# A change to a kernel

A Trainium2 kernel in raw Bass. Each change is traced through the code before it is run; then its result is given, and at the end why.

## The inputs

The reference program's inputs, by name, type and shape:

~~~text
L0_attn_x: float32 [4, 512, 256]
L0_attn_W_K: float32 [16, 128, 256]
L0_attn_W_Q: float32 [16, 128, 256]
L0_attn_W_V: float32 [16, 128, 256]
L0_attn_W_O: float32 [256, 2048]
L0_ffn_down_w: float32 [256, 128]
L0_ffn_down_b: float32 [128]
L0_ffn_up_w: float32 [128, 256]
L0_ffn_up_b: float32 [256]
L0_ffn_router_w: float32 [256, 8]
L0_ffn_router_b: float32 [8]
L0_ffn_shared_w1: float32 [128, 128]
L0_ffn_shared_b1: float32 [128]
L0_ffn_shared_w2: float32 [128, 128]
L0_ffn_shared_b2: float32 [128]
L0_ffn_core_w: float32 [256, 256]
L0_ffn_core_b: float32 [256]
L0_ffn_e0_w1: float32 [128, 128]
L0_ffn_e0_b1: float32 [128]
L0_ffn_e0_w2: float32 [128, 128]
L0_ffn_e0_b2: float32 [128]
L0_ffn_e1_w1: float32 [128, 256]
L0_ffn_e1_b1: float32 [256]
L0_ffn_e1_w2: float32 [256, 128]
L0_ffn_e1_b2: float32 [128]
L0_ffn_e2_w1: float32 [128, 384]
L0_ffn_e2_b1: float32 [384]
L0_ffn_e2_w2: float32 [384, 128]
L0_ffn_e2_b2: float32 [128]
L0_ffn_e3_w1: float32 [128, 512]
L0_ffn_e3_b1: float32 [512]
L0_ffn_e3_w2: float32 [512, 128]
L0_ffn_e3_b2: float32 [128]
L0_ffn_e4_w1: float32 [128, 128]
L0_ffn_e4_b1: float32 [128]
L0_ffn_e4_w2: float32 [128, 128]
L0_ffn_e4_b2: float32 [128]
L0_ffn_e5_w1: float32 [128, 256]
L0_ffn_e5_b1: float32 [256]
L0_ffn_e5_w2: float32 [256, 128]
L0_ffn_e5_b2: float32 [128]
L0_ffn_e6_w1: float32 [128, 384]
L0_ffn_e6_b1: float32 [384]
L0_ffn_e6_w2: float32 [384, 128]
L0_ffn_e6_b2: float32 [128]
L0_ffn_e7_w1: float32 [128, 512]
L0_ffn_e7_b1: float32 [512]
L0_ffn_e7_w2: float32 [512, 128]
L0_ffn_e7_b2: float32 [128]
L0_c: float32 [4, 256]
L0_wmod: float32 [256, 1536]
~~~

## The kernel

This version passes the check below. Parts that the changes do not touch are left out, as marked.

~~~python
from contextlib import ExitStack
import concourse.bass as bass
from concourse import mybir
F32 = mybir.dt.float32
F32R = mybir.dt.float32r
U32 = mybir.dt.uint32
ALU = mybir.AluOpType
ACT = mybir.ActivationFunctionType
AX = mybir.AxisListType
B, S, D, H, DH = 4, 512, 256, 16, 128
NU = B * H
NG = 4
HID = [128, 256, 384, 512, 128, 256, 384, 512]
NC = sum(HID) // 128
ORDER = [3, 2, 0, 1, 4, 5, 6, 7]
PLACE = [n for n, e in enumerate(ORDER) for _ in range(HID[e] // 128)]
LAG = 4
FIRST_ACC = 6
ONE_PIECE = range(9, 62)
EULER = 2.718281828459045
WARM = 60, 14, 16, 4, 24
WIDE = 64
INV = 1.0 / float(DH) ** 0.5
BIG = 3.0e38
F_W1, F_DOWN, F_CORE, F_UP, F_SH1, F_SH2, F_RT = 0, 2560, 2816, 3328, 3584, 3712, 3840
G_CORE, G_UP = F_W1, F_W1 + 512
F_END = 3856
W2_END = NC * 128
C_ID, C_MASK, C_EXM, C_IOTA, C_COST, C_RB, C_END = 0, 128, 640, 800, 808, 809, 810
D_ONE, D_LO, D_SIGN, D_GROUP, D_END = 0, 128, 129, 130, 134
B_DOWN, B_SH1, B_B1, B_SH2, B_END = 0, 1, 2, 22, 23
P_OFF = [0, 128, 384, 768]
S_AT = [(1, 0), (2, 256), (1, 128), (0, 0)]
S_ORDER = [(1, [0, 2]), (0, [3]), (2, [1])]
T_BLK = [(0, 4), (4, 3), (8, 2), (7, 1)]
def unit(u):
    return u // 16, (u % 16) // 4, u % 4
def attention_plan():
    pre, mid, post = {}, {}, {}
    fill = {}
    def put(where, i, *events):
        where.setdefault(i, []).extend(events)
    put(post, 0, ("ms",))
    for b in (1, 2, 3):
        i = (0, 2, 6)[b - 1]
        if b == 1:
            put(mid, (i, 0), ("h", b, 0))
            put(mid, (i, 1), ("h", b, 1))
            continue
        fill[i] = [[("st", b, 0)], [("st", b, 1)], [("st", b, 2)], [("st", b, 3)]]
        fill[i + 1] = [[("nm", b, 0)], [("nm", b, 1)]]
        put(mid, (i + 2, 0), ("h", b, 0))
        put(mid, (i + 2, 1), ("h", b, 1))
    for n in range(4, 16):
        put(pre, 16 * (n // 4 - 1) + 5 + 2 * (n % 4), ("wh", n))
    for n in range(16, 20):
        put(pre, 34 + n, ("wh", n))
    for b in range(2):
        fill[54 + 4 * b] = [[("st", B + b, k)] for k in range(4)]
        fill[55 + 4 * b] = [[("nm", B + b, 0)], [("nm", B + b, 1)]]
        put(mid, (56 + 4 * b, 0), ("h2", b, 0))
        put(mid, (56 + 4 * b, 1), ("h2", b, 1))
    put(post, 20, ("rb",))
    put(post, 55, ("rw",))
    plan = [("mod0",)] + [("st", 0, k) for k in range(4)] + [
        ("bs",), ("silu",), ("nb", 0), ("nm", 0, 0), ("nm", 0, 1), ("w0",), ("hx", 0), ("mod", 0), ("mod", 1), ("hx", 1),
        ("h", 0, 0), ("h", 0, 1), ("wc", 1), ("wh", 0), ("wh", 1), ("ld", 3), ("q", 0), ("k", 0), ("wh", 2), ("ob",), ("ld", 4),
        ("S", 0), ("st", 1, 0), ("st", 1, 1), ("st", 1, 2), ("st", 1, 3),
        ("q", 1), ("ri", 0), ("k", 1), ("norm", 0), ("nb", 1), ("ty", 0), ("v", 0, 0), ("nm", 1, 0), ("nm", 1, 1),
        ("tr", 0), ("S", 1), ("q", 2), ("k", 2), ("ri", 1), ("norm", 1), ("ty", 1), ("v", 0, 1), ("pt", 0), ("mg",),
        ("wh", 3), ("tr", 1)]
    loads = {1: [5]}
    for i, events in pre.items():
        for ev in events:
            if ev[0] == "wh":
                loads.setdefault(i + 1, []).append(ev[1] + 2)
    for i in range(NU - 3):
        steps = list(fill.get(i, []))
        def add(*events):
            for ev in events:
                plan.append(ev)
                if steps and ev[0] in ("S", "q", "wo", "z", "v"):
                    plan.extend(steps.pop(0))
        add(("S", i + 2))
        add(*mid.get((i, 0), []))
        add(("q", i + 3), ("k", i + 3), ("ri", i + 2), ("norm", i + 2))
        plan += [("wh", 20), ("wh", 21), ("ld", 22)] if i == NU - 4 else []
        if i >= 2:
            add(("wo", i // 2 - 1, i % 2))
        add(("ty", i + 2))
        add(*mid.get((i, 1), []))
        add(("v", i // 2 + 1, i % 2), ("pt", i + 1))
        plan += [("lo", 3), ("mh",)] if i == 0 else []
        add(*(ev for ev in pre.get(i, []) if ev[0] != "wh"))
        add(("z", i), *(ev for ev in pre.get(i, []) if ev[0] == "wh"), ("tr", i + 2))
        plan += [("ld", n) for n in loads.get(i, [])]
        plan += [ev for group in steps for ev in group]
        plan += post.get(i, [])
    u = NU - 1
    plan += [("S", u), ("r", 0), ("r", 1), ("rs", 0, 1), ("rs", 0, 2), ("rs", 0, 3), ("pt", u - 1), ("wo", u // 2 - 2, 1), ("ex", u),
             ("v", u // 2, 1), ("ri", u), ("ra", 0), ("rs", 0, 4), ("rs", 0, 5), ("rs", 0, 6), ("wx", u // 2 - 2, 1),
             ("rs", 0, 7), ("dn", 0), ("z", u - 2), ("rs", 0, 8), ("b1",), ("rs", 0, 9), ("rs", 0, 10)]
    return plan + [("norm", u), ("z", u - 1), ("no2", u), ("ty", u), ("tr", u)]
def ffn_plan():
    last = NU // 2 - 1
    at = {}
    def put(t, j, *events):
        at.setdefault((t, j), []).extend(events)
    put(0, 0, ("rs", 0, 11), ("rs", 0, 12))
    put(0, 1, ("wo", last - 1, 0), ("rs", 0, 13), ("rs", 0, 14))
    put(0, 2, ("wo", last - 1, 1), ("rs", 0, 15))
    put(0, 3, ("rs", 0, 16), ("wt", 0), ("wl", 0), ("wl", 1), ("wl", 2))
    put(0, 4, ("pt", NU - 1), ("wx", last - 1, 0), ("wx", last - 1, 1))
    put(0, 8, ("z", NU - 1), ("wh", 22), ("st", 6, 0), ("st", 6, 1))
    put(0, 9, ("st", 6, 2), ("st", 6, 3))
    put(0, 10, ("wo", last, 0), ("nb", 6), ("nm", 6, 0))
    put(0, 11, ("wo", last, 1), ("wl", 3), ("nm", 6, 1), ("d0", 0), ("d0", 1), ("d0", 2))
    put(0, 12, ("dn", 1))
    put(0, 13, ("h2", 2, 0))
    put(0, 15, ("h2", 2, 1), ("st", 7, 0))
    put(0, 16, ("st", 7, 1), ("st", 7, 2))
    put(0, 17, ("st", 7, 3), ("dta", 0))
    put(0, 18, ("nb", 7), ("dta", 1))
    put(0, 19, ("nm", 7, 0), ("dta", 2))
    put(0, 20, ("nm", 7, 1))
    put(1, 0, ("dt",))
    put(1, 2, ("h2", 3, 0))
    put(1, 3, ("D", 1))
    put(1, 17, ("dn", 2))
    put(1, 5, ("h2", 3, 1))
    put(1, 6, ("hs", 0, 0), ("r", 2))
    put(1, 7, ("D", 0))
    put(1, 8, ("gx", 0, 0), ("hs", 0, 1), ("r", 3))
    put(1, 10, ("gx", 0, 1))
    put(1, 9, ("rs", 1, 1), ("rs", 1, 2), ("rs", 1, 3))
    put(1, 12, ("ra", 1))
    for k, j in enumerate((13, 13, 13, 13, 16, 16, 16, 17, 17, 18, 18, 19, 19), 4):
        put(1, j, ("rs", 1, k))
    put(1, 19, ("wt", 1))
    for t in range(1, B):
        first = t == 1
        put(t, 0, ("xb", t - 1))
        if not first:
            put(t, 3, ("D", t))
        put(t, 7 if first else 6, ("o", t - 1))
        put(t, 12 if first else 8, ("up", t - 1, 0))
        put(t, 14 if first else 9, ("up", t - 1, 1))
        put(t, 11 if first else 9, ("hs", t, 0))
        put(t, 15 if first else 11, ("gx", t, 0), ("hs", t, 1))
        put(t, 18 if first else 14, ("gx", t, 1))
        if t == 2:
            put(t, 17, ("dn", t + 1))
    put(B - 1, 4, ("xb", B - 1))
    put(B - 1, 10, ("gw", 0), ("gw", 1))
    put(B - 1, 13, ("gw", 2))
    chunks = B * (NC + 1)
    plan, later = [], []
    for n in range(chunks + LAG + 1):
        m = n - LAG
        if 0 <= m < chunks and EXP_OF(m) != EXP_OF(m + 1) and EXP_OF(m) != (0, 1) or m == FIRST_ACC:
            t, e = EXP_OF(m) if m != FIRST_ACC else (0, 1)
            plan.append(("acc", t, e))
            if e and 8 * t + e + 3 < 8 * B:
                later.append(8 * t + e + 3)
        while later and ("wt", later[0] // 16) in plan and ("wl", 3) in plan:
            plan.append(("wl", later.pop(0)))
        if n < chunks:
            plan.append(("w1", n))
        if LAG <= n < chunks + LAG:
            plan.append(("w2", m))
        plan += at.get(divmod(n, NC + 1), [])
    plan += [("ug", B - 1, 0), ("ug", B - 1, 1), ("o", B - 1), ("up", B - 1, 0), ("up", B - 1, 1)]
    return plan
def EXP_OF(n):
    t, j = divmod(n, NC + 1)
    return t, (0 if j == 0 else 1 + PLACE[j - 1])
MISC = {"h": True, "q": True, "k": True, "v": True, "z": True, "wo": False, "h2": True, "r": True,
        "dn": True, "up": False, "D": False, "mg": False, "ms": False, "dt": False}
BY_V = (22,)
CAST_BY_POOL = (1, 20, 21)
ACT_NM = ((0, 1), (1, 0), (1, 1), (6, 0), (6, 1), (7, 0), (7, 1))
NB_AT = {0: 1, 1: 2, 6: 3, 7: 4}
OWN = [("acc", B - 1, 8)]
def build(nc, x, ct, wmod, wat, wfa, wfb, cst, dcs, bcol, b2, ub, cb, out, scr, scw):
    attention = attention_plan()
    plan = attention + ffn_plan()
    use, rd, last_of, bank_no, used_before = {}, {}, {}, {}, {}
    for n, ev in enumerate(plan):
        if ev[0] in MISC:
            use[ev] = len(use)
            free = range(5 if n < len(attention) else 2)
            bank_no[ev] = min(free, key=lambda k: use[last_of[k]] if k in last_of else -1)
            used_before[ev] = last_of.get(bank_no[ev])
            last_of[bank_no[ev]] = ev
            if MISC[ev[0]]:
                rd[ev] = len(rd)
    accs = [ev for ev in plan if ev[0] in ("acc",)]
    acc_no = {ev[1:]: n for n, ev in enumerate(accs)}
    last_chunk = {}
    first_chunk = {}
    for n in range(B * (NC + 1)):
        last_chunk[EXP_OF(n)] = n
        first_chunk.setdefault(EXP_OF(n), n)
    with ExitStack() as ctx:
        def sb(name, cols, dt=F32, parts=128):
            return ctx.enter_context(nc.sbuf_tensor(name, [parts, cols], dt))
        def sem(name):
            return ctx.enter_context(nc.semaphore(name))
        hh, hl = sb("hh", 4096, F32R), sb("hl", 4096, F32R)
        W = [sb("W0", 8192, F32R), sb("W1", 8192, F32R)]
        X = sb("X", 4096)
        tmp = sb("tmp", 1024)
        fb = sb("fb", 1024)
        stage = sb("stage", 2048)
        cc = sb("cc", C_END)
        gab = sb("gab", 1024 + 1280)
        bc = sb("bc", B_END)
        bx = sb("bx", 128, parts=48)
        dc = sb("dc", D_END)
        oub = sb("oub", 256)
        modt = sb("modt", 32)
        sil = sb("sil", 16)
        silw = sb("silw", 2 * WIDE)
        mv = sb("mv", 8 + 24)
        rs = sb("rs", 16)
        sm = sb("sm", 4)
        nb = sb("nb", 4)
        ri = sb("ri", 4)
        small = sb("small", 40)
        rt = sb("rt", 256)
        ebase = sb("ebase", 8)
        rb, tt, wr = sb("rb", 256), sb("tt", 256), sb("wr", 32, F32R)
        wx, wT0 = sb("wx", 256, F32R), sb("wT0", 256, F32R)
        g0 = sb("g0", 20 + 160)
        Dz = sb("Dz", 128, mybir.dt.bfloat16)
        g0z = sb("g0z", 320, F32R)
        with ExitStack() as att:
            def sa(name, cols, dt=F32):
                return att.enter_context(nc.sbuf_tensor(name, [128, cols], dt))
            qk = sa("qk", 2048, F32R)
            PB = sa("PB", 1280)
            pt0 = sa("pth0", 1280, F32R), sa("ptl0", 1280, F32R)
            vh, v3 = zip(*((sa(f"vh{n}", 768, F32R), sa(f"v3{n}", 256)) for n in range(2)))
            vl = sa("vl0", 1024, F32R), sa("vl1", 1024, F32R)
            pt1 = sa("pth1", 1280, F32R), sa("ptl1", 1280, F32R)
            pth, ptl = [pt0[0], pt1[0]], [pt0[1], pt1[1]]
            zt = sa("zt", 2048, F32R)
        ur = sb("ur", 2048, F32R)
        Gr = sb("Gr", 4096, F32R)
        G4h = sb("G4h", 512, F32R)
        gob = sb("gob", 256)
        ol, oh = sb("ol", 512, F32R), sb("oh", 512, F32R)
        Dm, G4l = sb("Dm", 512, F32R), sb("G4l", 512, F32R)
        prod = sb("prod", 1024)
        gxh, gxl = sb("gxh", 2048, F32R), sb("gxl", 2048, F32R)
        wT = wT0, sb("wT1", 256, F32R)
        PS = [ctx.enter_context(nc.psum_tensor(f"S{n}", [128, 512], F32)) for n in range(3)]
        PT = [ctx.enter_context(nc.psum_tensor(f"T{n}", [128, 512], F32)) for n in range(2)]
        M = [ctx.enter_context(nc.psum_tensor(f"M{n}", [128, 512], F32)) for n in range(3)]
        HID_AT = PS + M[2:]
        ident = cc[:, C_ID:C_ID + 128]
        Yt = gab[:, 1024:2304]
        mask = cc[:, C_MASK:C_MASK + 512]
        s_x = [sem(f"s_x{b}") for b in range(B)]
        s_xh, s_nb = sem("s_xh"), sem("s_nb")
        s_ct, s_wm, s_wm2, s_c, s_b, s_bc, s_g, s_gb = (sem(n) for n in ("s_ct", "s_wm", "s_wm2", "s_c", "s_b", "s_bc", "s_g", "s_gb"))
        s_st = [sem("s_st0"), sem("s_st1")]
        s_wh, s_wl, s_wd, s_w1 = sem("s_wh"), sem("s_wl"), sem("s_wd"), sem("s_w1")
        s_sil, s_mod, s_mc, s_gr, s_gd = (sem(n) for n in ("s_sil", "s_mod", "s_mc", "s_gr", "s_gd"))
        mf, mh, me = sem("mf"), sem("mh"), sem("me")
        s_S, s_M, s_E, s_ty = (sem(n) for n in ("s_S", "s_M", "s_E", "s_ty"))
        s_pt = [sem("s_pt0"), sem("s_pt1")]
        s_ph, s_pl, s_pv = sem("s_ph"), sem("s_pl"), sem("s_pv")
        s_v, s_a, s_mh = sem("s_v"), sem("s_a"), sem("s_mh")
        s_ve, s_r0, s_xn = sem("s_ve"), sem("s_r0"), sem("s_xn")
        s_le, s_ra = sem("s_le"), sem("s_ra")
        s_f1, s_gh, s_gl, s_o, s_ac = (sem(n) for n in ("s_f1", "s_gh", "s_gl", "s_o", "s_ac"))
        s_y, s_hs, s_xg, s_xl = (sem(n) for n in ("s_y", "s_hs", "s_xg", "s_xl"))
        s_g0, s_gz, s_dt, s_dc = (sem(n) for n in ("s_g0", "s_gz", "s_dt", "s_dc"))
        s_z = sem("s_z")
        s_xb = sem("s_xb")
        s_id = sem("s_id")
        s_ri, s_P3, s_rt, s_st_ = sem("s_ri"), sem("s_P3"), sem("s_rt"), sem("s_st_")
        s_ob, s_d0, s_rb, s_dd, s_rw, s_wr, s_pc = (sem(n) for n in ("s_ob", "s_d0", "s_rb", "s_dd", "s_rw", "s_wr", "s_pc"))
        s_q0 = sem("s_q0")
        s_yq, s_ya, s_oa, s_up = (sem(n) for n in ("s_yq", "s_ya", "s_oa", "s_up"))
        s_st2, s_w0, s_w0h, s_w0l, s_h0 = (sem(n) for n in ("s_st2", "s_w0", "s_w0h", "s_w0l", "s_h0"))
        s_pa, s_oc = sem("s_pa"), sem("s_oc")
        s_gw, s_gwh, s_gwl = sem("s_gw"), sem("s_gwh"), sem("s_gwl")
        s_ws = [sem(f"s_ws{t}") for t in range(B)]
        s_wb = [sem(f"s_wb{n}") for n in range(4)]
        s_fin, s_out = sem("s_fin"), sem("s_out")
        def bank(ev):
            return (M + PT)[bank_no[ev]]
        def quarter(cx):
            return (PS[cx % 2] if cx % 2 else bank(("up", B - 1, cx // 2)))[:, 0:256] if cx < 3 else PS[0][:, 0:256]
        def hi_done(eng, n):
            if n in CAST_BY_POOL:
                eng.wait_ge(s_w1, 1 + CAST_BY_POOL.index(n))
            else:
                eng.wait_ge(s_wh, n + 1 - sum(m < n for m in CAST_BY_POOL))
        def lo_done(eng, n):
            if n in BY_V:
                eng.wait_ge(s_wd, 1 + BY_V.index(n))
            else:
                eng.wait_ge(s_wl, n + 1)
        def hT(b, k):
            s = slice(b * 1024 + k * 512, b * 1024 + k * 512 + 512)
            return hh[:, s], hl[:, s]
        def hTc(b, k, c):
            s = slice(b * 1024 + k * 512 + c * 128, b * 1024 + k * 512 + c * 128 + 128)
            return hh[:, s], hl[:, s]
        def wt(slot, at, n):
            return W[slot][:, at:at + n], W[slot][:, 4096 + at:4096 + at + n]
        def v_at(p, c2):
            s = slice(512 * c2, 512 + 256 * c2)
            return vh[p % 2][:, s], vl[p % 2][:, s]
        def z_half(u, c2):
            e = u % 2
            return 2 * e + c2 if u // 2 % 2 == 0 else e + 2 * c2
        def zs(u):
            if u == NU - 2:
                both = ur[:, 1024:2048].rearrange("p (s a n) -> p s a n", s=2, a=2)
                return both[:, :, 0], both[:, :, 1]
            n, m = z_half(u, 0), z_half(u, 1)
            both = zt[:].rearrange("p (s a n) -> p s a n", s=4, a=2)[:, n:m + 1:m - n]
            return both[:, :, 0], both[:, :, 1]
        def zc(u, c2, c):
            if u == NU - 2:
                o = 1024 + c2 * 512 + 128 * c
                return ur[:, o:o + 128], ur[:, o + 256:o + 384]
            o = z_half(u, c2) * 512 + 128 * c
            return zt[:, o:o + 128], zt[:, o + 256:o + 384]
        def P_blocks(i, j0, n):
            a = P_OFF[i] + 128 * j0
            return PB[:, a:a + 128 * n].rearrange("p (j s c) -> p j c s", s=32, c=4)
        def Y_blocks(k, n):
            return Yt.rearrange("p (c k r) -> p k c r", c=4, k=10)[:, k:k + 3 * n - 2:3]
        def turned(u, b):
            src = Yt[32 * b:32 * b + 32, :].rearrange("p (c n) -> p c n", c=4)
            return ptl[u % 2][:, 320 * b:320 * b + 320].bitcast(F32), src
        def pt_part(t, c):
            return t[:].rearrange("p (b n) -> p b n", b=4)[:, :, 0:224] if c == 0 else \
                t[:].rearrange("p (b n) -> p b n", b=4)[:, :, 256:320]
        def pt_block(t, j):
            k, n = T_BLK[j]
            return t[:].rearrange("p (b k r) -> p k b r", b=4, k=10)[:, k:k + n]
        def u_at(t):
            o = (t % 2) * 1024
            return ur[:, o:o + 512], ur[:, o + 512:o + 1024]
        def gx_at(t, k):
            o = (t % 2) * 1024 + k * 512
            return gxh[:, o:o + 512], gxl[:, o:o + 512]
        def acc_at(t):
            return stage[:, 1024 + (t % 2) * 512:1536 + (t % 2) * 512]
        first_block = {"q": rt[:, 0:128], "k": rt[:, 128:256]}
        def Gs(n):
            k = (n + 2) % 5
            if k == 4:
                return G4h[:], G4l[:]
            return Gr[:, k * 1024:k * 1024 + 512], Gr[:, k * 1024 + 512:k * 1024 + 1024]
        def wb_at(i):
            o = (i % 4 > 1) * 512
            return (gab if i % 4 in (0, 3) else tmp)[:, o:o + 512]
        def xn_at(ev):
            return stage[:, 0:1024] if ev[:2] in (("h2", 2), ("h2", 3)) else tmp[:]
        def lane(pair, a, n):
            return pair[0][:, a:a + n], pair[1][:, a:a + n]
        def piece(n):
            if n < 16:
                return wat[n // 4][:, (n % 4) * 1024:(n % 4) * 1024 + 1024], (n // 4) % 2, (n % 4) * 1024, 1024
            if n < 20:
                a = (n - 16) * 1024
                w = min(1024, F_END - a)
                return wfa[:, a:a + w], 0, a, w
            a = (n - 20) * 1024
            w = min(1024, W2_END - a)
            return wfb[:, a:a + w], 1, a, w
        def staged(n, w):
            return fb[:, 0:w] if n == 2 else stage[:, (n % 2) * 1024:(n % 2) * 1024 + w]
        def staged_done(eng, n):
            if n == 2:
                eng.wait_ge(s_st2, 16)
            else:
                eng.wait_ge(s_st[n % 2], 16 * (n // 2 + (n % 2 or n == 0)))
        w0_src = gab[:, 1024:1536]
        def w0(a):
            s = slice(128 * a, 128 * a + 128)
            return pth[1][:, s], ptl[1][:, s]
        def piece_after(n):
            if n < 8:
                return None
            if n < 20:
                return ("wo", 8 * (n // 4) - 9, 1)
            return (("q", NU - 1), ("k", NU - 1), ("v", NU // 2 - 1, 1))[n - 20]
        tmp_read = [use[("h", b, 1)] + 1 for b in range(B)] + [use[("h2", b, 1)] + 1 for b in range(B)]
        def rt_done(p, k):
            return 16 * p + k
        def group(b, h):
            return 2 * (b % 2) + h
        block = ctx.enter_context(nc.Block())
        @block.sync
        def _(sp):
            def load(n):
                src, _, _, w = piece(n)
                sp.dma_start(staged(n, w), src).then_inc(s_st2 if n == 2 else s_st[n % 2], 16)
            def load_x(b):
                sp.dma_start(X[:, b * 1024:b * 1024 + 1024], x[:, b * 1024:b * 1024 + 1024]).then_inc(s_x[b], 16)
            for n, done in enumerate((s_x[0], s_xh)):
                sp.dma_start(X[:, 512 * n:512 * n + 512], x[:, 512 * n:512 * n + 512]).then_inc(done, 16)
            sp.dma_start(cc[:, 0:128], cst[:, 0:128]).then_inc(s_id, 16)
            sp.dma_start(PB[:, 0:1024], wmod[:, 0:1024]).then_inc(s_wm, 16)
            heads = wat[0][:, 0:2048].rearrange("p (a n) -> p a n", n=512)[:, :, 0:128]
            sp.dma_start(w0_src.rearrange("p (a n) -> p a n", n=128), heads).then_inc(s_w0, 16)
            load(0)
            sp.dma_start(cc[:, 128:], cst[:, 128:]).then_inc(s_c, 16)
            load(1)
            load(2)
            load_x(1)
            sp.dma_start(X[:, 2048:4096], wmod[:, 1024:3072]).then_inc(s_wm2, 16)
            for ev in plan:
                if ev[0] == "ms":
                    sp.wait_ge(mf, use[ev] + 1)
                    load_x(2)
                    load_x(3)
                elif ev[0] == "ld":
                    n = ev[1]
                    lo_done(sp, n - 2 if n != 4 else 0)
                    load(n)
                elif ev[0] == "wt":
                    p = ev[1]
                    sp.wait_ge(s_rt, rt_done(p, 16))
                    for t in (2 * p, 2 * p + 1):
                        for h in range(2):
                            q = 32 * group(t, h)
                            sp.dma_start(scw[8 * t:8 * t + 8, 256 * h:256 * h + 256],
                                         tt[q + 24:q + 32, :]).then_inc(s_ws[t], 16)
                elif ev[0] == "wl":
                    i = ev[1]
                    sp.wait_ge(s_ws[i // 8], 32)
                    if i in (0, 3):
                        sp.wait_ge(me, use[("wo", NU // 2 - 5 + 4 * (i == 3), 1)] + 1)
                    elif i < 3:
                        sp.wait_ge(mf, use[("h2", 1, 1)] + 1)
                    else:
                        sp.wait_ge(s_ac, acc_no[divmod(i - 4, 8)[0], (i - 4) % 8 + 1] + 1)
                    row = i // 8 * 8 + ORDER[i % 8]
                    sp.dma_start(wb_at(i), scw[row:row + 1, :].broadcast_to([128, 512])).then_inc(s_wb[i % 4], 16)
                elif ev[0] == "tr":
                    u = ev[1]
                    sp.wait_ge(s_ty, u + 1)
                    if u >= 2:
                        sp.wait_ge(mf, use[("z", u - 2)] + 1)
                    for b in range(4):
                        sp.dma_start(*turned(u, b)).then_inc(s_pt[u % 2], 16)
                elif ev == ("z", NU - 1):
                    sp.wait_ge(s_gd, 32)
                    sp.wait_ge(s_pt[1], 64 * (NU // 2))
                    flat = scr[1].rearrange("(o b) n -> o (b n)", o=1)
                    sp.dma_start(gab[:, 1024:2048], flat.broadcast_to([128, 1024])).then_inc(s_gb, 16)
                elif ev[0] == "up" and (ev[2] == 1 or ev[1] == B - 1):
                    _, t, c = ev
                    sp.wait_ge(s_fin, 2 * t + c + 1 + (t == B - 1) * (c + 1))
                    s = slice(t * 1024 + 512 * c * (t == B - 1), t * 1024 + 512 * (c + 1))
                    sp.dma_start(out[:, s], X[:, s]).then_inc(s_out, 16)
            sp.wait_ge(s_out, 16 * (B + 1))
        @block.gpsimd
        def _(pool):
            pool.memset(rs[:, 12:16], -0.5).then_inc(s_mh, 1)
            pool.memset(ebase[:], float(EULER)).then_inc(s_mh, 1)
            pool.dma_start(bc[:], bcol).then_inc(s_bc, 16)
            pool.memset(bx[:], 0).then_inc(s_mh, 1)
            pool.wait_ge(s_mh, 3)
            pool.dma_start(bx[0:8, :], b2).then_inc(s_b, 16)
            ln_no = 0
            for ev in plan:
                if ev[0] == "bs":
                    pool.dma_start(oub[:], ub.broadcast_to([128, 256])).then_inc(s_b, 16)
                    pool.dma_start(gab[:, 0:256], cb.broadcast_to([128, 256])).then_inc(s_b, 16)
                if ev[0] == "st" and ev[2] == 3:
                    if ln_no == 0:
                        pool.wait_ge(s_mh, 2)
                    pool.wait_ge(s_ve, ln_no + 1)
                    pool.tensor_tensor(rs[:, 4:8], rs[:, 0:4], rs[:, 12:16], ALU.pow).then_inc(s_r0, 1)
                    ln_no += 1
                if ev == ("w0",):
                    pool.wait_ge(s_w0h, 1)
                    pool.tensor_tensor(ptl[1][:, 0:512], w0_src, pth[1][:, 0:512].bitcast(F32), ALU.subtract).then_inc(s_w0l, 1)
                if ev[0] == "ob":
                    pool.wait_ge(s_b, 48)
                    pool.wait_ge(s_bc, 16)
                    pool.tensor_tensor(oub[:], oub[:], gab[:, 0:256], ALU.add).then_inc(s_ob, 1)
                    pool.tensor_scalar(bc[:, B_SH2:B_SH2 + 1], bc[:, B_SH2:B_SH2 + 1], 0.1, 1.0, ALU.mult, ALU.mult).then_inc(s_ob, 1)
                if ev[0] == "mg":
                    rg, g1, g2 = fb[0:4, 0:512], gab[0:4, 0:512], gab[0:4, 512:1024]
                    pool.wait_ge(s_ob, 2)
# ... lines 497 to 597 left out
                if ev[0] == "xb":
# ... lines 599 to 608 left out
                    pool.tensor_tensor(y, y, gg.broadcast_to([128, 4, 256]), ALU.add).then_inc(s_xb, 1)
                if ev[0] == "up" and ev[1] < B - 1:
                    _, t, c = ev
                    y = X[:, t * 1024 + c * 512:t * 1024 + c * 512 + 512]
# ... lines 613 to 616 left out
        def _(act):
            act.dma_start(sil[:, 0:8], ct).then_inc(s_ct, 16)
            def exps(u, ns):
                for n in ns:
                    bk, chunks = S_ORDER[n]
                    act.wait_ge(s_M, 3 * u + n + 1)
                    if u > 0 and n == 0:
                        act.wait_ge(s_ty, u)
                    for i in chunks:
                        w = 128 * (i + 1)
                        a = S_AT[i][1]
                        ins = act.activation(PB[:, P_OFF[i]:P_OFF[i] + w], PS[bk][:, a:a + w], ACT.Exp,
                                             bias=nb[:, i:i + 1], scale=-1.0, accum_out=sm[:, i:i + 1])
                    ins.then_inc(s_E, 1)
            for ev in plan:
                kind = ev[0]
                if kind == "mod0":
                    act.wait_ge(s_ct, 16)
                    act.activation(sil[:, 8:16], sil[:, 0:8], ACT.Exp, scale=-1.0).then_inc(s_sil, 1)
                elif kind == "b1":
                    act.wait_ge(s_bc, 16)
# ... lines 638 to 662 left out
                elif kind in ("h", "h2"):
# ... lines 664 to 669 left out
                    scale = modt[:, o + 8 + 4 * k + b:o + 9 + 4 * k + b]
                    act.activation(hT(b, k)[0], bank(ev)[:], ACT.Identity, bias=bias, scale=scale).then_inc(mh, 1)
                    if ev != ("h", 0, 0):
                        act.activation(bank(ev)[:], bank(ev)[:], ACT.Identity, bias=bias, scale=scale).then_inc(s_v, 1)
                elif kind in ("norm", "no2"):
                    u = ev[1]
# ... lines 676 to 679 left out
                elif kind in ("q", "k", "v", "z"):
# ... lines 681 to 687 left out
                    else:
                        dst = zs(ev[1])[0]
                    src = bank(ev)[:].rearrange("p (s n) -> p s n", s=2) if kind == "z" else bank(ev)[:]
                    if kind == "v" and ev[2] == 1:
                        act.copy(v3[ev[1] % 2][:], bank(ev)[:, 256:512])
                        src = bank(ev)[:, 0:256]
                    act.copy(dst, src).then_inc(mh, 1)
                    if kind == "q" and ev[1] >= 2:
# ... lines 696 to 711 left out
                elif kind == "r":
# ... lines 713 to 718 left out
                    for h in range(2):
                        q = 32 * group(b, h)
                        ins = act.activation(rb[q:q + 16, :], bank(ev)[0:16, 256 * h:256 * h + 256], ACT.Identity,
                                             bias=cc[0:16, C_RB:C_RB + 1])
                    ins.then_inc(mh, 1)
# ... lines 724 to 728 left out
                elif kind == "dn":
                    t = ev[1]
                    act.wait_ge(mf, use[ev] + 1)
                    if t:
                        act.wait_ge(me, use[("dn", t - 1)] + 1)
                    act.activation(u_at(t)[0], bank(ev)[:], ACT.Gelu,
                                   bias=bc[:, B_DOWN:B_DOWN + 1]).then_inc(mh, 1)
                    act.activation(bank(ev)[:], bank(ev)[:], ACT.Gelu,
                                   bias=bc[:, B_DOWN:B_DOWN + 1]).then_inc(s_v, 1)
                elif kind == "gx":
                    _, t, k = ev
                    act.wait_ge(s_xl, 2 * t + k)
                    if t >= 2:
                        act.wait_ge(mf, use[("up", t - 2, 1)] + 1)
                    act.wait_ge(s_hs, 2 * t + k + 1)
                    act.activation(stage[:, 512:1024], stage[:, 0:512], ACT.Gelu).then_inc(s_v, 1)
# ... lines 745 to 755 left out
        def _(pe):
            def mm3(o, lhs, rhs, start, stop, **kw):
                pe.matmul(o, lhs[0], rhs[0], start=start, stop=False, **kw)
                pe.matmul(o, lhs[0], rhs[1], start=False, stop=False, **kw)
                return pe.matmul(o, lhs[1], rhs[0], start=False, stop=stop, **kw)
            pe.wait_ge(s_z, 1)
            def warm(n):
                for _ in range(n):
                    pe.matmul(PS[2][:, 0:128], Dz[:], Dz[:], start=True, stop=True)
            warm(WARM[0])
            pe.wait_ge(s_ve, 1)
# ... lines 767 to 770 left out
            for ev in plan:
                kind = ev[0]
                if kind in MISC:
                    m = use[ev]
                    o = bank(ev)
                    if used_before[ev] and kind != "dt":
                        pe.wait_ge(me, use[used_before[ev]] + 1)
                if kind == "mod":
# ... lines 779 to 783 left out
                    for m, n in enumerate((ev[1], 2 + ev[1])):
                        for k in range(2):
                            ins = pe.matmul(PS[ev[1]][:, WIDE * m:WIDE * m + WIDE], wm[:, k, 128 * n:128 * n + 128], wide[:, k, :],
                                            start=(k == 0), stop=(k == 1))
                    ins.then_inc(s_mod, 1)
# ... lines 789 to 800 left out
                elif kind == "hx" or kind in ("h", "h2") and ev[:2] != ("h", 0):
                    if kind == "hx":
                        ev = ("h", 0, ev[1])
                        o = bank(ev)
                    _, b, k = ev
                    if k == 0:
# ... lines 807 to 814 left out
                elif ev == ("q", 0):
                    both = (o, 0), (bank(("k", 0)), 2)
                    pe.wait_ge(s_w0l, 1)
                    for k in range(2):
# ... lines 819 to 853 left out
                elif kind == "S":
# ... lines 855 to 862 left out
                    for n, (bk, chunks) in enumerate(S_ORDER):
                        if u > 0:
                            pe.wait_ge(s_E, 3 * u - 3 + n + 1)
                        for i in chunks:
                            a, w = S_AT[i][1], 128 * (i + 1)
                            if i == 0 and u in ONE_PIECE:
                                pe.matmul(PS[bk][:, a:a + w], first_block["q"], first_block["k"], start=True, stop=True)
                            else:
                                ins = mm3(PS[bk][:, a:a + w], lane(q, 128 * i, 128), lane(kk, 0, w), True, True)
                        ins.then_inc(s_S, 1)
                elif kind == "z":
# ... lines 874 to 930 left out
                elif kind == "w2":
                    n = ev[1]
                    t, j = divmod(n, NC + 1)
                    X_ = acc_no[EXP_OF(n)]
# ... lines 935 to 953 left out
                elif kind == "dta":
                    o = bank(("dt",))
                    if ev[1] == 0:
                        lo_done(pe, 22)
# ... lines 958 to 977 left out
                elif kind == "ug":
                    _, t, c2 = ev
                    o = bank(("up", t, c2))
                    pe.wait_ge(me, use[used_before[("up", t, c2)]] + 1)
                    pe.wait_ge(s_xl, 2 * t + 2)
                    pe.wait_ge(s_gwl, 1)
                    for c in range(2):
                        cx = 2 * c2 + c
                        oo = quarter(cx)
                        for k in range(2):
                            mm3(oo, lane(gx_at(t, k), 128 * cx, 128),
                                wt(0, G_CORE + 256 * k, 256), k == 0, False)
                elif kind == "up":
                    _, t, c2 = ev
                    pe.wait_ge(s_xl, 2 * t + 2)
                    for c in range(2):
                        cx = 2 * c2 + c
                        oo = quarter(cx) if t == B - 1 else o[:, 256 * c:256 * c + 256]
                        for k in range(2 if t < B - 1 else 0):
                            mm3(oo, lane(gx_at(t, k), 128 * cx, 128), wt(0, F_CORE + 256 * k, 256), k == 0, False)
                        pe.wait_ge(s_oc, t + 1 + (c2 if t == B - 1 else 0))
                        w = wt(0, F_UP if t < B - 1 else G_UP, 256)
                        ins = mm3(oo, lane((oh, ol), 128 * cx, 128), w, False, True)
                        if t == B - 1 and c == 0:
                            ins.then_inc(s_up, 1)
                    ins.then_inc(mf, 1)
        @block.vector
        def _(v):
            chain = [0]
            s_l = ctx.enter_context(nc.semaphore("s_l"))
            def link(ins):
                chain[0] += 1
                ins.then_inc(s_l, 1)
                v.wait_ge(s_l, chain[0])
            def bcast(ap, shape):
                return ap.broadcast_to(shape)
# ... lines 1014 to 1021 left out
                def per(ap):
                    return bcast(ap.rearrange("p (a n) -> p a n", n=1), [128, n, 8])
# ... lines 1024 to 1069 left out
            def silu():
                v.wait_ge(s_ct, 16)
                v.wait_ge(s_z, 2)
                v.wait_ge(s_sil, 1)
                link(v.tensor_scalar(sil[:, 8:16], sil[:, 8:16], 1.0, None, ALU.add))
                link(v.reciprocal(sil[:, 8:16], sil[:, 8:16]))
                a, c = (sil[:, 8 * n:8 * n + 8].rearrange("p (k n) -> p k n", k=2) for n in (1, 0))
                v.tensor_tensor(silw[:].rearrange("p (k n) -> p k n", k=2)[:, :, 0:4], a, c, ALU.mult).then_inc(s_sil, 1)
            xv = 0
            for ev in plan:
# ... lines 1080 to 1083 left out
                elif kind == "mod":
                    k = ev[1]
                    v.wait_ge(s_mod, k + 1)
                    v.tensor_copy(modt[:, 4 * k:4 * k + 4], PS[k][:, 0:4])
                    v.tensor_scalar(modt[:, 8 + 4 * k:12 + 4 * k], PS[k][:, WIDE:WIDE + 4], 1.0, None, ALU.add).then_inc(s_mc, 1)
                elif kind == "mg":
                    v.wait_ge(mf, use[ev] + 1)
                    lo_done(v, 2)
                    v.tensor_copy(fb[0:4, 0:512], bank(ev)[0:4, :]).then_inc(me, 1)
                elif kind == "ms":
                    v.wait_ge(mf, use[ev] + 1)
                    parts = bank(ev)[:, 0:64].rearrange("p (a n) -> p a n", n=16)[:, :, 0:4]
                    m2 = modt[:, 16:32].rearrange("p (a n) -> p a n", n=4)
                    v.tensor_copy(m2[:, 0:2], parts[:, 0:2])
# ... lines 1098 to 1147 left out
                elif kind in ("h", "h2"):
# ... lines 1149 to 1151 left out
                    if ev == ("h", 0, 0):
                        v.wait_ge(s_mc, 1)
                        v.tensor_scalar(bank(ev)[:], bank(ev)[:], modt[:, 8:9], modt[:, 0:1], ALU.mult, ALU.add).then_inc(s_h0, 1)
                        v.wait_ge(s_h0, 1)
                    else:
                        xv += 1
                        v.wait_ge(s_v, xv)
                    v.tensor_tensor(lo, bank(ev)[:], hi.bitcast(F32), ALU.subtract).then_inc(me, 1)
                elif kind in ("q", "k", "v", "z"):
                    v.wait_ge(mh, rd[ev] + 1)
# ... lines 1162 to 1167 left out
                    else:
                        hi, lo = zs(ev[1])
                    src = bank(ev)[:].rearrange("p (s n) -> p s n", s=2) if kind == "z" else bank(ev)[:]
                    if kind == "v" and ev[2] == 1:
                        src = bank(ev)[:, 0:256]
                    v.tensor_tensor(lo, src, hi.bitcast(F32), ALU.subtract).then_inc(me, 1)
                elif kind == "S":
# ... lines 1175 to 1179 left out
                    for n, (bk, chunks) in enumerate(S_ORDER):
                        v.wait_ge(s_S, 3 * u + n + 1)
                        for i in chunks:
                            a, w = S_AT[i][1], 128 * (i + 1)
                            ins = v.tensor_tensor_reduce(PS[bk][:, a:a + w], PS[bk][:, a:a + w],
                                                         mask[:, 512 - w:512], -INV, BIG, ALU.add, ALU.min,
                                                         nb[:, i:i + 1])
# ... lines 1187 to 1208 left out
                elif kind == "wo":
# ... lines 1210 to 1217 left out
                    v.tensor_tensor(fb[:, c2 * 512:c2 * 512 + 512].rearrange("p (a n) -> p a n", a=2),
                                    bank(ev)[:].rearrange("p (a n) -> p a n", a=2), bcast(ga, [128, 2, 256]),
                                    ALU.mult).then_inc(me, 1)
                elif kind == "r":
# ... lines 1222 to 1247 left out
                elif kind == "dta" and ev[1] == 2:
                    o = bank(("dt",))
                    v.wait_ge(s_dt, 1)
                    dx = bx[32:48, :]
                    link(v.tensor_copy(dx, o[0:16, 0:128]))
                    v.tensor_tensor(dx, o[0:16, 128:256], dx, ALU.add).then_inc(s_dc, 1)
                elif kind == "dt":
                    o = bank(ev)
                    v.wait_ge(mf, use[ev] + 1)
                    hi, lo, all4 = tt[:, 0:128].bitcast(F32R), o[:, 256:384], o[:, 384:512]
# ... lines 1258 to 1262 left out
                    link(v.scalar_tensor_tensor(out=all4, in0=hi.bitcast(F32), scalar=dc[:, D_SIGN:D_SIGN + 1], in1=lo,
                                                op0=ALU.mult, op1=ALU.add))
                    own = dc[:, D_GROUP:D_GROUP + 4].rearrange("p (a n) -> p a n", n=1)
                    v.tensor_tensor(Dm[:].rearrange("p (a n) -> p a n", a=4),
                                    bcast(all4.rearrange("p (a n) -> p a n", a=1), [128, 4, 128]),
                                    bcast(own, [128, 4, 128]), ALU.mult).then_inc(me, 1)
                elif kind == "D":
                    t = ev[1]
                    if t == 0:
                        v.wait_ge(s_pa, 8)
                        v.wait_ge(mf, use[ev] + 1)
                        v.tensor_tensor(acc_at(t), acc_at(t), bank(ev)[:], ALU.add).then_inc(me, 1)
                    else:
                        v.wait_ge(mf, use[ev] + 1)
                        if t >= 2:
                            v.wait_ge(s_oc, t - 1)
                        v.tensor_scalar(acc_at(t), bank(ev)[:], bc[:, B_SH2:B_SH2 + 1], None, ALU.add).then_inc(me, 1)
                elif kind == "acc" and ev not in OWN:
                    _, t, e = ev
# ... lines 1282 to 1303 left out
                elif kind == "o" and ev[1] == B - 1:
# ... lines 1305 to 1308 left out
                    v.wait_ge(s_pa, i - 1)
                    v.wait_ge(mf, use[("up", t - 1, 1)] + 1)
                    halves = slice(0, 256), slice(256, 512)
                    q, y = prod[:, (i % 2) * 512:(i % 2) * 512 + 512], acc_at(t)
# ... lines 1313 to 1321 left out
                elif kind == "o":
# ... lines 1323 to 1325 left out
                    else:
                        v.wait_ge(s_pa, 8 * t + 8)
                        v.wait_ge(mf, use[("up", t - 1, 1)] + 1)
                    link(v.tensor_copy(oh[:], acc_at(t)))
                    v.tensor_tensor(ol[:], acc_at(t), oh[:].bitcast(F32), ALU.subtract).then_inc(s_oc, 1)
                elif kind == "dn":
# ... lines 1332 to 1334 left out
                    hi, lo = u_at(ev[1])
                    v.tensor_tensor(lo, bank(ev)[:], hi.bitcast(F32), ALU.subtract).then_inc(me, 1)
                elif kind == "gx":
                    _, t, k = ev
# ... lines 1339 to 1343 left out
                elif kind == "w1":
# ... lines 1345 to 1349 left out
                    v.tensor_tensor(lo, HID_AT[n % 4][:], hi.bitcast(F32), ALU.subtract).then_inc(s_gl, 1)
                elif kind == "up" and ev[1] == B - 1:
                    _, t, c2 = ev
                    y = X[:, t * 1024 + c2 * 512:t * 1024 + c2 * 512 + 512]
# ... lines 1354 to 1357 left out
                    v.tensor_tensor(y[:, 256:512], quarter(2 * c2 + 1), y[:, 256:512], ALU.add).then_inc(s_fin, 1)
                elif kind == "up":
                    _, t, c2 = ev
                    v.wait_ge(mf, use[ev] + 1)
# ... lines 1362 to 1367 left out
                    g = gab[:, 1024 + t * 256:1280 + t * 256].rearrange("p (a n) -> p a n", a=1)
                    v.tensor_tensor(f, bank(ev)[:].rearrange("p (a n) -> p a n", a=2), bcast(g, [128, 2, 256]),
                                    ALU.mult).then_inc(me, 1)
def kernel(**inputs):
# ... lines 1372 to 1374 left out
    A = {k: np.asarray(v) for k, v in inputs.items()}
    f = "L0_ffn_"
    def rowsplit(w):
        k = w.shape[0] // 128
        return w.reshape(k, 128, -1).transpose(1, 0, 2).reshape(128, -1)
    def perhead(w):
        return w.reshape(4, 4, 128, 2, 128).transpose(0, 4, 3, 1, 2).reshape(4, 128, 1024)
# ... lines 1382 to 1400 left out
    for q in range(4):
        for r in range(3):
            a = 32 * q + 8 * r
            dcs[0:8, a:a + 8] = 1
            dcs[32:48, a:a + 8] = np.tile(np.eye(8), (2, 1))
# ... lines 1406 to 1419 left out
    for name, a in ins.items():
        arrays["in_" + name] = np.ascontiguousarray(a)
        aps[name] = nc.dram_tensor("in_" + name, a.shape, F32, kind="ExternalInput").ap()
    out = nc.dram_tensor("out_0", (128, 4096), F32, kind="ExternalOutput").ap()
    scr = nc.dram_tensor("scr", (2, 4, 256), F32, kind="Internal").ap()
    scw = nc.dram_tensor("scw", (8 * B, 512), F32, kind="Internal").ap()
# ... lines 1426 to 1430 left out
~~~

## The check

Each version is built for the chip and then run in the instruction-level simulator with its race detector on. The run must end, and the outputs must be finite and agree with the reference within bounds. A version can fail by a data race, a semaphore race, a deadlock, NaN or inf, wrong values, a read of memory that it has not written, or a refusal by the build. The simulator fills memory that was never written with NaN and refuses most reads of bytes that still belong to an earlier tile.

## Change 1, to the kernel above

~~~diff
--- before.py
+++ after.py
@@ -219,7 +219,7 @@
         dc = sb("dc", D_END)
         oub = sb("oub", 256)
         modt = sb("modt", 32)
-        sil = sb("sil", 16)
+        sil = sb("sil", 24)
         silw = sb("silw", 2 * WIDE)
         mv = sb("mv", 8 + 24)
         rs = sb("rs", 16)
@@ -245,7 +245,7 @@
             pt1 = sa("pth1", 1280, F32R), sa("ptl1", 1280, F32R)
             pth, ptl = [pt0[0], pt1[0]], [pt0[1], pt1[1]]
             zt = sa("zt", 2048, F32R)
-        ur = sb("ur", 2048, F32R)
+        ur = sb("ur", 8 + 2048, F32R)[:, 8:8 + 2048]
         Gr = sb("Gr", 4096, F32R)
         G4h = sb("G4h", 512, F32R)
         gob = sb("gob", 256)
@@ -293,7 +293,8 @@
         def bank(ev):
             return (M + PT)[bank_no[ev]]
         def quarter(cx):
-            return (PS[cx % 2] if cx % 2 else bank(("up", B - 1, cx // 2)))[:, 0:256] if cx < 3 else PS[0][:, 0:256]
+            own = bank(("up", B - 1, cx // 2)) if cx % 2 == 0 else PS[1] if cx == 1 else PS[0]
+            return own[:, 0:256]
         def hi_done(eng, n):
             if n in CAST_BY_POOL:
                 eng.wait_ge(s_w1, 1 + CAST_BY_POOL.index(n))
~~~

### Trace

1. The diff, hunk by hunk.
 - `sil` goes from 16 to 24 fp32 columns. SBUF only; later buffers may move.
 - `ur` is allocated with 2056 columns and used as the view `[:, 8:2056]`. Its data, and every buffer after it (`Gr`, `G4h`, `gob`, `ol`, `oh`, `Dm`, `G4l`, `prod`, `gxh`, `gxl`, `wT1`), move 8 columns later.
 - `quarter(cx)` is rewritten. It touches PSUM banks `PS[0]`, `PS[1]` and the two `up` banks of t = 3.

2. `quarter`. Old: cx=0 gives `bank(("up",3,0))`, cx=1 `PS[1]`, cx=2 `bank(("up",3,1))`, cx=3 `PS[0]`. New: cx=0 gives `bank(("up", 3, 0))`, cx=1 `PS[1]`, cx=2 `bank(("up", 3, 1))`, cx=3 `PS[0]`. All four agree, each with `[:, 0:256]`. This hunk closes as an identity.

3. `sil`. The accesses are `sil[:, 0:8]` and `sil[:, 8:16]`; `silw`'s operands use n = 1 and 0 of 8 columns. Columns 16 to 23 are neither written nor read in the printed lines. The first operands keep their offsets within the buffer, so no value changes.

4. Is there space? Before `att`, the columns in fp32 are: hh+hl 8192, W 16384, X 4096, tmp+fb+stage 4096, cc 810, gab 2304, bc 23, bx 128, dc 134, oub 256, modt 32, sil 24, silw 128, mv 32, rs 16, sm+nb+ri 12, small 40, rt 256, ebase 8, rb+tt 512, wr 32, wx+wT0 512, g0 180, Dz 64, g0z 320. Sum 38591, or 154364 bytes. The `att` group is 2048+1280+2560+2048+2048+2560+2048 = 14592, or 58368 bytes. Total 212732 bytes against about 208 KiB. Rounding each size up to 32 bytes adds 100 (cc 24, bc 4, dc 8, sm/nb/ri 48, g0 16): 212832, which fits. The later group is 2056+4096+512+256+1024+1024+1024+4096+256 = 14344, less than 14592. Space closes.

5. Is `ur` as a view legal? Uses are slices such as `ur[:, o:o + 512]`, and `ur[:, 1024:2048].rearrange(...)`. `Yt` is likewise a view that is sliced and rearranged. Legal; the start is element-aligned.

6. What do the moved buffers lie on? Both groups together cannot fit, and `att` closes before `ur` is made, so the later group reuses its bytes. Counted from the group's start: qk 0–2048, PB 2048–3328, pth0 to 4608, ptl0 to 5888, vh0 to 6656, v30 to 6912. Before the change `ur` was 0–2048, exactly `qk`. Now `ur` data is 8–2056, so `ur[:, 2040:2048]` is `PB[:, 0:8]`.

7. Is `ur[:, 2040:2048]` touched while `PB` is live? `zs(62)` takes `ur[:, 1024:2048]` as s=2, a=2, n=256: hi is 1024–1280 and 1536–1792, lo is 1280–1536 and 1792–2048. The lo write therefore covers `PB[:, 0:8]`. It is Vector's `v.tensor_tensor(lo, src, hi.bitcast(F32), ALU.subtract).then_inc(me, 1)`.

8. When is `PB[:, 0:8]` needed? `P_OFF[0]` = 0, so it holds probabilities of chunk 0, keys 0 to 7, written by `exps(63, ...)`. The attention plan ends `("norm", u), ("z", u - 1), ("no2", u), ("ty", u), ("tr", u)` with u = 63. `P_blocks` reads `PB` from `P_OFF[i]`, and `Y_blocks` fills `Yt` for the transposition. The bodies of `norm`, `no2` and `ty` are left out. The plan still puts Vector's z(62) lo write after the exps of unit 63 and before the blocks of unit 63 are gathered. So live probabilities are overwritten by residuals.

9. Does a wait order the two? The z branch waits `v.wait_ge(mh, rd[ev] + 1)`, which puts ScalarE's `exps` and `norm` before the lo write. `no2` comes after the z copy on ScalarE, and no printed line makes it wait for this `me`. A `ty` read of the fresh bytes on Vector also needs its own wait: the Trainium skill's VectorE page states that the DRAIN does not make a same-engine read-after-write safe. The kernel uses `link` for such pairs, but the z lo write carries only `me`, whose printed waiters are PE, ScalarE's `dn` and SP. With `PB` and `ur` formerly disjoint, nothing had to order this pair.

10. The remaining moves. `Gr` now covers 2056–6152, `G4h` reaches 8 columns into v30, `oh` into vl0, `G4l` into vl1, `prod` into pth1. Each boundary formerly met an `att` boundary, so each is another candidate overlap; step 8 comes before most of them.

11. Weighing. Steps 2 to 5 close. The fault is the lo write of z(62) onto `PB[:, 0:8]`, between unit 63's probabilities and their use, on every schedule. With the race detector on, the unordered accesses (z lo write against the `no2`/`ty` accesses) should be reported first; if hidden waits order them, wrong values in the last head's first rows follow. The forecast is a data race.

Verdict before the run: it fails with a data race (chance of passing: 5 in 100).

### Result

The version failed with a data race.

~~~text
RaceCondition: Single-core race (core 0)
READ(PB) without proper synchronization with prior op WRITE(ur) which is DVE instruction #1334, but this READ is only synchronized with DVE instructions through #1332.
Prior Instruction I-11784 : DVE TensorTensor wait:S[mh]>=270 out=[dt.float32r@ur_set+1288:[[2056, 128], [512, 2], [1, 256]]] in=[dt.float32@M1_set:[[512, 128], [1, 512]], dt.float32@ur_set+1032:[[2056, 128], [512, 2], [1, 256]]] op=AluOpType.subtract  update:S[me]++1
Current Instruction I-11789 : DVE StreamTranspose wait:S[s_P3]>=254 out=[dt.float32@gab_set+1024:[[2304, 128], [320, 4], [1, 32]]] in=[dt.float32@PB_set:[[1280, 128], [1, 4], [4, 32]]] 
~~~

## Why change 1 failed

Another version passed the same check. Against the failing version:

~~~diff
--- before.py
+++ after.py
@@ -219,7 +219,7 @@
         dc = sb("dc", D_END)
         oub = sb("oub", 256)
         modt = sb("modt", 32)
-        sil = sb("sil", 24)
+        sil = sb("sil", 16)
         silw = sb("silw", 2 * WIDE)
         mv = sb("mv", 8 + 24)
         rs = sb("rs", 16)
@@ -237,6 +237,7 @@
         with ExitStack() as att:
             def sa(name, cols, dt=F32):
                 return att.enter_context(nc.sbuf_tensor(name, [128, cols], dt))
+            skip = sa("skip", 8)
             qk = sa("qk", 2048, F32R)
             PB = sa("PB", 1280)
             pt0 = sa("pth0", 1280, F32R), sa("ptl0", 1280, F32R)
@@ -245,7 +246,7 @@
             pt1 = sa("pth1", 1280, F32R), sa("ptl1", 1280, F32R)
             pth, ptl = [pt0[0], pt1[0]], [pt0[1], pt1[1]]
             zt = sa("zt", 2048, F32R)
-        ur = sb("ur", 8 + 2048, F32R)[:, 8:8 + 2048]
+        ur = sb("ur", 2048, F32R)
         Gr = sb("Gr", 4096, F32R)
         G4h = sb("G4h", 512, F32R)
         gob = sb("gob", 256)
~~~

`ur` reuses the bytes of the closed `att` group. Counted in columns from the group's start, `qk` fills 0–2048 and `PB` begins at 2048. `ur = sb("ur", 8 + 2048, F32R)[:, 8:8 + 2048]` puts the view at 8–2056, so `ur[:, 2040:2048]` is `PB[:, 0:8]`. For u = 62 `zs` returns a lo part whose second run, from `ur_set+1288` plus 512, is columns 1800–2056. That is I-11784, which signals `me`. I-11789, a StreamTranspose into `gab_set+1024`, then reads PB columns 0–127 after waiting on `s_P3`. Its waits cover DVE only through #1332, and the write is #1334.

The rule comes from the message, and the VectorE skill page agrees: the DRAIN does not make a same-engine read-after-write safe.

In the passing kernel the last lo run ended at 2048, where `PB` began; disjoint bytes were the protection. Restoring `ur = sb("ur", 2048, F32R)` cures this. `skip = sa("skip", 8)` also moves `PB` to 2056, though the `ur` line alone already suffices. `sil` moves both groups alike and is not involved. A chip would be harmed: residuals of unit 62 and probabilities of unit 63 share eight columns, and a wait alone would not restore what the write destroyed.

The trace in hindsight. Steps 6 to 9 decided it: the 8-column overlap, the u = 62 lo write, and the Vector read lacking a wait. The message confirms the pair on DVE. Step 9's other candidate, ScalarE's `no2`, is not named. Step 10 is false in "Each boundary formerly met an `att` boundary": `Gr` ended at 6144, inside `vh0` (5888–6656), and `ol` at 7424, inside `vh1` (6912–7680). The overlaps it names are recounted right; whether any raced is not run. In the passing version those four are gone, since `v30` starts at 6664 and `G4h` ends at 6656. Steps 8 and 9 rested on left-out `norm`, `no2` and `ty` bodies; the message settles that a PB read follows the write.

To carry over. When a buffer that reuses a closed group's bytes is padded or shifted, lay both groups out by column and check each pair that newly overlaps for a wait and for data still live, same-engine pairs included.
